# A change to a kernel

A Trainium2 kernel in raw Bass. Each change is traced through the code before it is run; then its result is given, and at the end why.

## The inputs

The reference program's inputs, by name, type and shape:

~~~text
x: float32 [32, 100, 256]
ctx_1024: float32 [32, 361, 256]
L0_attn_Wq_down: float32 [256, 1024]
L0_attn_Wk_down: float32 [256, 1024]
L0_attn_Wv_down: float32 [256, 1024]
L0_attn_Wq_up_c: float32 [64, 8]
L0_attn_Wq_up_e: float32 [64, 8]
L0_attn_Wk_up_c: float32 [64, 8]
L0_attn_Wk_up_e: float32 [64, 8]
L0_attn_Wv_up: float32 [64, 16]
L0_attn_Wc: float32 [256, 256]
L0_xattn_Wq: float32 [256, 256]
L0_xattn_bq: float32 [256]
L0_xattn_Wk: float32 [256, 256]
L0_xattn_bk: float32 [256]
L0_xattn_Wv: float32 [256, 256]
L0_xattn_bv: float32 [256]
L0_xattn_Wo: float32 [256, 256]
L0_xattn_bo: float32 [256]
L0_ffn_gate_w: float32 [64, 256]
L0_ffn_gate_b: float32 [64]
L0_ffn_w1: float32 [64, 176, 256]
L0_ffn_w2: float32 [64, 256, 176]
L0_ffn_w3: float32 [64, 176, 256]
L0_ffn_ws1: float32 [352, 256]
L0_ffn_ws2: float32 [256, 352]
L0_ffn_ws3: float32 [352, 256]
L1_attn_Wq: float32 [256, 256]
L1_attn_bq: float32 [256]
L1_attn_Wk: float32 [256, 256]
L1_attn_bk: float32 [256]
L1_attn_Wv: float32 [256, 256]
L1_attn_bv: float32 [256]
L1_attn_Wo: float32 [256, 256]
L1_attn_bo: float32 [256]
L1_xattn_Wqkv: float32 [768, 256]
L1_xattn_Wout: float32 [256, 256]
L1_xattn_b_out: float32 [256]
L1_xattn_Wgate: float32 [256, 256]
L1_xattn_b_gate: float32 [256]
L1_xattn_gamma: float32 [256]
L1_xattn_beta: float32 [256]
L1_ffn_norm1_w: float32 [256]
L1_ffn_w1: float32 [1024, 256]
L1_ffn_act_scale: float32 [1]
L1_ffn_act_bias: float32 [1]
L1_ffn_norm2_w: float32 [1024]
L1_ffn_w2: float32 [256, 1024]
~~~

## The kernel

This version passes the check below. Parts that the changes do not touch are left out, as marked.

~~~python
from contextlib import ExitStack
import numpy as np
import concourse.bass as bass
from concourse import mybir
F32 = mybir.dt.float32
F32R = mybir.dt.float32r
BF16 = mybir.dt.bfloat16
U32 = mybir.dt.uint32
ALU = mybir.AluOpType
ACT = mybir.ActivationFunctionType
AXIS_X = mybir.AxisListType.X
T = 100
D = 256
P = 128
KC = D // P
HEADS = 16
DH = D // HEADS
# ... lines 18 to 26 left out
    def before(i, u, j=0, steps=1):
# ... lines 28 to 51 left out
    def sb(self, name, shape, dt=F32):
        return self.ctx.enter_context(self.nc.sbuf_tensor(f"{self.stage}_{name}", shape, dt))
# ... lines 54 to 85 left out
        self.wo = self.keep("wo", [P, KC, D], w["L0_xattn_Wo"].rearrange(kp, p=P))
# ... lines 87 to 115 left out
        self.wo = self.keep("wo", [P, KC, D], w["L1_woT"].rearrange(kp, p=P))
# ... lines 117 to 194 left out
def self_attention(nc, NB, x_in, x_out, w, later_weights):
# ... lines 196 to 198 left out
    with ExitStack() as ctx:
# ... lines 200 to 227 left out
        yT = s.sb("yT", [P, KC, T])
# ... lines 229 to 254 left out
        y_turned, rec_ready, y_ready = s.sem("y_turned"), s.sem("rec_ready"), s.sem("y_ready")
        yT_turned, yT_ready, o_done, r_ready = (s.sem(n) for n in ("yT_turned", "yT_ready", "o_done", "r_ready"))
# ... lines 257 to 260 left out
        with nc.Block() as block:
            @block.sync
            def _(sp):
# ... lines 264 to 269 left out
                def residual(b):
                    k = b[1] % 2
                    sp.wait_ge(r_ready, at(b, 1, -1))
                    sp.dma_start(x_res[:, k, :], x_in[b[0] * 2 + b[1]]).then_inc(res_loaded[k], 16)
# ... lines 274 to 302 left out
            def _(pe):
# ... lines 304 to 347 left out
                def turn_kq(b, half, out_between):
# ... lines 349 to 355 left out
                    elif out_between:
                        pe.wait_ge(r_ready, at(later(b, -4), 1, 1))
# ... lines 358 to 401 left out
                def attend(b):
                    k = b[1] % 2
                    pe.wait_ge(exp_ready, at(b, 1, 1))
                    pe.wait_ge(v_ready, at(b, 1, 1))
                    pe.wait_ge(y_ready, at(later(b, -1), 1, 1))
                    for j in range(G):
                        for h in range(HPG):
                            o = (h * G + j) * T
                            last = nc.tensor.matmul(C[3][32 * h:32 * h + 32, j * T:(j + 1) * T], v1[:, k, 4 * j + h, :], prob[:, o:o + T],
                                                    start=True, stop=True)
                    last.then_inc(av_done, 1)
# ... lines 413 to 417 left out
                def turn_y(b, keys_between):
                    pe.wait_ge(y_ready, at(b, 1, 1))
                    if keys_between:
                        pe.wait_ge(kqT_ready, at(later(b, 3), 2, 2))
                    else:
                        pe.wait_ge(r_ready, at(later(b, -1), 1, 1))
                    for c in range(KC):
                        last = nc.tensor.transpose(C[2][:, c * T:(c + 1) * T], y[:, c * P:(c + 1) * P], ident[:T, :T])
                    last.then_inc(yT_turned, 1)
# ... lines 427 to 461 left out
            def _(act):
# ... lines 463 to 485 left out
                def y_out(b):
                    act.wait_ge(yT_turned, at(b, 1, 1))
                    act.wait_ge(o_done, at(later(b, -1), 1, 1))
                    nc.scalar.activation(yT[:].rearrange("p c t -> p (c t)"), C[2][:, 0:KC * T], ACT.Copy).then_inc(yT_ready, 1)
# ... lines 490 to 560 left out
            def _(dve):
# ... lines 562 to 565 left out
                for sem, per in ((roped, 1), (masked_ready, 1), (max_ready, 1), (rec_ready, 1), (y_ready, 1), (r_ready, 1), (o_stats_ready, 1), (o_mv_ready, 1),
# ... lines 567 to 585 left out
                def mask(b):
                    dve.wait_ge(scored, at(b, 1, 1))
                    dve.wait_ge(max_ready, at(later(b, -1), 1, 1))
                    nc.vector.tensor_tensor(masked[:].rearrange("p h (j t) -> p h j t", t=T), A[:T, :, 0:G * T].rearrange("p h (j t) -> p h j t", t=T),
                                            later_keys[:].unsqueeze(1).unsqueeze(1).to_broadcast([T, HPG, G, T]), ALU.add).then_inc(masked_ready, 1)
# ... lines 591 to 597 left out
                def divide(b):
                    dve.wait_ge(y_turned, at(b, 1, 1))
                    heads = C[3][:T, :].rearrange("p (h d) -> p h d", d=32)
                    nc.vector.reciprocal(rec[:].unsqueeze(2), heads[:, :, DH:DH + 1]).then_inc(rec_ready, 1)
                    dve.wait_ge(rec_ready, at(b, 1, 1))
                    dve.wait_ge(yT_turned, at(later(b, -1), 1, 1))
                    nc.vector.tensor_tensor(y[:].rearrange("p (h d) -> p h d", d=DH), heads[:, :, 0:DH],
                                            rec[:].unsqueeze(2).to_broadcast([T, HEADS, DH]), ALU.mult).then_inc(y_ready, 1)
                def add_residual(b):
# ... lines 607 to 610 left out
                    nc.vector.tensor_tensor(r[:], C[2][:T, 0:D], x_res[:, k, :], ALU.add).then_inc(r_ready, 1)
                    dve.wait_ge(r_ready, at(b, 1, 1))
# ... lines 613 to 638 left out
def cross_attention_strided(nc, NB, x_in, x_out, w, src_len, slot_rows, contrib, held):
# ... lines 640 to 649 left out
    with held.ctx:
# ... lines 651 to 654 left out
        wo = held.wo
# ... lines 656 to 662 left out
        x_bo = s.sb("x_bo", [T, 2, D])
# ... lines 664 to 673 left out
        yT = s.sb("yT", [P, KC, T])
# ... lines 675 to 695 left out
        p_turned, pT_ready, av_done, rec_ready, y_ready = (s.sem(n) for n in ("p_turned", "pT_ready", "av_done", "rec_ready", "y_ready"))
        y_turned, yT_ready, o_done, xbo_ready, r_ready = (s.sem(n) for n in ("y_turned", "yT_ready", "o_done", "xbo_ready", "r_ready"))
# ... lines 698 to 709 left out
        with nc.Block() as block:
# ... lines 711 to 756 left out
            def _(pe):
# ... lines 758 to 780 left out
                def queries(b):
# ... lines 782 to 820 left out
                def mix(b):
# ... lines 822 to 824 left out
                    pe.wait_ge(r_ready, at(later(b, -1), 1, 1))
# ... lines 826 to 828 left out
                def turn_y(b):
                    pe.wait_ge(y_ready, at(b, 1, 1))
                    for c in range(KC):
                        last = nc.tensor.transpose(AV[:, c * T:(c + 1) * T], y[:, c * P:(c + 1) * P], ident[:T, :T])
                    last.then_inc(y_turned, 1)
# ... lines 834 to 906 left out
            def _(pool):
# ... lines 908 to 915 left out
                def add_bias(b):
                    k = b[1] % 2
                    pool.wait_ge(res_loaded[k], loads_of(b, 1))
                    pool.wait_ge(r_ready, at(later(b, -2), 1, 1))
                    nc.gpsimd.tensor_tensor(x_bo[:, k, :], x_res[:, k, :], bo[:], ALU.add).then_inc(xbo_ready, 1)
# ... lines 921 to 932 left out
            def _(dve):
                for sem in (k_ready, first_max, max_ready, less_ready, pT_ready, rec_ready, y_ready, r_ready, stats_ready, mv_ready, var_ready,
# ... lines 935 to 952 left out
                def keys_out(b):
                    dve.wait_ge(k_done, at(b, 1, 1))
                    dve.wait_ge(scored, at(later(b, -1), 1, 1))
                    nc.vector.tensor_tensor(kT[:], KT[:, 0:KC * KPH].rearrange("p (g s) -> p g s", s=KPH),
                                            bk[:].unsqueeze(2).to_broadcast([P, KC, KPH]), ALU.add).then_inc(k_ready, 1)
# ... lines 958 to 966 left out
                def residual(b):
                    k = b[1] % 2
                    dve.wait_ge(o_done, at(b, 1, 1))
                    dve.wait_ge(xbo_ready, at(b, 1, 1))
                    dve.wait_ge(out_ready, at(later(b, -2), 1, 1))
                    nc.vector.tensor_tensor(r[:, k, :], AV[:T, D:2 * D], x_bo[:, k, :], ALU.add).then_inc(r_ready, 1)
                def moments(b):
                    k = b[1] % 2
                    dve.wait_ge(r_ready, at(b, 1, 1))
# ... lines 976 to 984 left out
                def divide(b):
                    dve.wait_ge(av_done, at(b, 1, 1))
                    dve.wait_ge(y_ready, at(b, 1, 0))
# ... lines 988 to 990 left out
                    nc.vector.tensor_tensor(y[:].rearrange("t (n two c) -> t n two c", two=2, c=HD), products()[:, :, :, 0:HD],
                                            rec[:].unsqueeze(3).to_broadcast([T, PAIRS, 2, HD]), ALU.mult).then_inc(y_ready, 1)
# ... lines 993 to 1020 left out
def route(nc, NB, x_in, w, slot_rows, xz, held, ffn):
    NT = NB * T // P
    M = FS // HC
    with held.ctx:
# ... lines 1025 to 1070 left out
        hot_ready, chosen_ready, counted, th_ready, h1_ready, hT_ready = (s.sem(n) for n in (
# ... lines 1072 to 1085 left out
        with nc.Block() as block:
# ... lines 1087 to 1172 left out
            def _(act):
                for sem in (xT_ready, e_ready, th_ready):
# ... lines 1175 to 1186 left out
                def gates(b):
# ... lines 1188 to 1190 left out
                    nc.scalar.activation(th[:], H1[k][:HC, :], ACT.Tanh, scale=0.5).then_inc(th_ready, 1)
# ... lines 1192 to 1217 left out
            def _(dve):
# ... lines 1219 to 1250 left out
                def mark(b):
# ... lines 1252 to 1254 left out
                    nc.vector.tensor_tensor(hot[:, k], expert_no[:].unsqueeze(1).to_broadcast([P, TOPK, EXPERTS]),
                                            top_i[:, k, 0:TOPK].unsqueeze(2).to_broadcast([P, TOPK, EXPERTS]), ALU.is_equal).then_inc(hot_ready, 1)
# ... lines 1257 to 1266 left out
                def gate_hidden(b):
                    k = b[1] % 2
                    dve.wait_ge(th_ready, at(b, 1, 1))
# ... lines 1270 to 1287 left out
                def pick(b, n):
# ... lines 1289 to 1295 left out
                    ins = nc.vector.tensor_tensor(picked[:, 1 - n], hot[:, k], what.unsqueeze(1).to_broadcast([P, TOPK, EXPERTS]), ALU.mult)
# ... lines 1297 to 1315 left out
                def body(b, has):
                    now, prev = has(0), has(-1)
                    if now:
                        invert(b)
                    if prev:
# ... lines 1321 to 1323 left out
                    if prev:
# ... lines 1325 to 1328 left out
                    if prev:
# ... lines 1330 to 1332 left out
                    if prev:
# ... lines 1334 to 1338 left out
                    if prev:
# ... lines 1340 to 1342 left out
                    if prev:
# ... lines 1344 to 1346 left out
                    if prev:
# ... lines 1348 to 1372 left out
def experts(nc, NB, w, slot_rows, contrib, held):
    with held.ctx:
        s, U = held.s, held.s.U
        done, before = counts(U)
# ... lines 1377 to 1396 left out
        xT_ready, th_ready, y_ready = s.sem("xT_ready"), s.sem("th_ready"), s.sem("y_ready")
# ... lines 1398 to 1400 left out
        with nc.Block() as block:
# ... lines 1402 to 1418 left out
            def _(pool):
                with pool.Fori(0, N) as i:
                    pool.wait_ge(places_known, done(i, U - 1))
                    pool.sem_inc(places_seen, 1)
                    for u in range(U):
                        pool.wait_ge(y_ready, done(i, u))
# ... lines 1425 to 1430 left out
            def _(pe):
# ... lines 1432 to 1434 left out
                with pe.Fori(0, EXPERTS // U) as i:
                    for u in range(U):
                        pe.wait_ge(x_loaded[u], 16 * i + 16)
                        pe.wait_ge(y_ready, before(i, u))
# ... lines 1439 to 1460 left out
            def _(act):
                for sem in (xT_ready, th_ready, y_ready):
                    act.sem_inc(sem, U)
                def body(i, first):
# ... lines 1465 to 1467 left out
                    for u in range(U):
                        act.wait_ge(up_done, done(i, u))
                        nc.scalar.activation(th[:, u, :], B[u][:, 0:FE], ACT.Tanh, scale=0.5).then_inc(th_ready, 1)
                    for u in range(U):
# ... lines 1472 to 1475 left out
                        nc.scalar.activation(y[:, u, :], B[u][:, 0:D], ACT.Copy, scale=sums[:, u, 0:1]).then_inc(y_ready, 1)
# ... lines 1477 to 1480 left out
            def _(dve):
# ... lines 1482 to 1487 left out
                def read_records(i):
                    for u in range(U):
                        dve.wait_ge(x_loaded[u], 16 * i + 16)
                    dve.wait_ge(y_ready, before(i, U - 1))
                    dve.wait_ge(expert_ready, i + 1)
                    nc.vector.tensor_tensor(mine[:], x_t[:, :, CHOICE:CHOICE + TOPK], expert[:].unsqueeze(2).to_broadcast([P, U, TOPK]),
# ... lines 1494 to 1497 left out
                    nc.vector.tensor_tensor(found[:, :, 1, :], mine[:], choice_no[:].unsqueeze(1).to_broadcast([P, U, TOPK]),
# ... lines 1499 to 1509 left out
                def body(i, first):
                    read_records(i)
                    for u in range(U):
                        dve.wait_ge(th_ready, done(i, u))
# ... lines 1514 to 1525 left out
def linear_attention(nc, NB, xz, contrib, x_out, held):
    EPS = 1e-6
    NU = NB // 2
    W2T = 2 * T
    HC8 = HEADS // KC
    LINES = 2 * GROUPS * HEADS
    with held.ctx:
# ... lines 1533 to 1535 left out
        wo = held.wo
# ... lines 1537 to 1548 left out
        x_bo = s.sb("x_bo", [T, 2, 2, D])
# ... lines 1550 to 1555 left out
        wt2 = s.sb("wt2", [P, KC, LINES])
# ... lines 1557 to 1559 left out
        clipped = s.sb("clipped", [LINES // 2, T])
        ecs = s.sb("ecs", [LINES // 2, T])
        esum = s.sb("esum", [LINES // 2, 1])
        rec = s.sb("rec", [LINES // 2, 1])
# ... lines 1564 to 1570 stand in the diff
        x_o = s.sb("x_o", [T, 2, 2, D])
        spare = s.sb("spare", [T, 1])
        power = s.sb("power", [T, 4])
        ln_eps = s.sb("ln_eps", [T, 4])
# ... lines 1575 to 1582 left out
        X = [s.ps(f"X{k}", [P, 512]) for k in range(8)]
# ... lines 1584 to 1586 left out
        KEY, QUERY = 0, 1
        w_in = held.w_in
        power_set, half_set, wt_zero = (s.sem(n) for n in ("power_set", "half_set", "wt_zero"))
# ... lines 1590 to 1594 left out
        qk_done, th_ready, qk_ready, qke_ready = (s.sem(n) for n in ("qk_done", "th_ready", "qk_ready", "qke_ready"))
        v_done, v_ready, qk_turned, tok_ready = (s.sem(n) for n in ("v_done", "v_ready", "qk_turned", "tok_ready"))
# ... lines 1597 to 1601 left out
        kv_done, kv_ready, attended, g_ready, y_ready = (s.sem(n) for n in ("kv_done", "kv_ready", "attended", "g_ready", "y_ready"))
        y_turned, yT_ready, o_done, r_ready, out_ready = (s.sem(n) for n in ("y_turned", "yT_ready", "o_done", "r_ready", "out_ready"))
# ... lines 1604 to 1611 left out
        def wide(ap):
            return ap.rearrange("t two d -> t (two d)")
        def group(of, two):
            return slice(2 * HEADS * (2 * of + two), 2 * HEADS * (2 * of + two) + 2 * HEADS)
        def place(of, c):
            return 2 * c + (1 - of)
        def by_head(of):
            o = SHARES + of * (LINES // 2)
            return X[5][:T, o:o + LINES // 2].rearrange("t (two h) -> t two h", two=2)[:, :, 0:HEADS]
        with nc.Block() as block:
            @block.sync
            def _(sp):
# ... lines 1624 to 1649 left out
                periods(sp, NU, FIRST, LAST, REACH, body, 4)
                for k in range(2):
                    sp.wait_ge(stored[k], 16 * (NU // 2) + 16)
            @block.gpsimd
            def _(pool):
                for sem in (nmean_ready, var_ready, rstd_ready, shift_ready):
                    pool.sem_inc(sem, LEAD - 2)
# ... lines 1657 to 1663 stand in the diff
                nc.gpsimd.memset(power[:], -0.5).then_inc(power_set, 1)
                pool.wait_ge(power_set, 1)
                def add_halves(b, of):
                    k = b[1] % 2
# ... lines 1668 to 1693 left out
                def keep(b):
# ... lines 1695 to 1698 left out
                    pool.wait_ge(r_ready, at(later(b, -2), 1, 1))
                    nc.gpsimd.tensor_tensor(x_bo[:, k], x_3[:, k], bo[:].unsqueeze(1).to_broadcast([T, 2, D]), ALU.add).then_inc(kept, 1)
# ... lines 1701 to 1711 left out
                periods(pool, NU, FIRST, LAST, REACH, body, 4)
            @block.tensor
            def _(pe):
# ... lines 1715 to 1718 left out
                def turn_rows(b):
                    k = b[1] % 2
                    pe.wait_ge(x3_ready, at(b, 1, 1))
                    pe.wait_ge(tok_ready, at(later(b, -1), 2, 2))
                    for c in range(KC):
                        for two in range(2):
                            o = c * W2T + two * T
                            last = nc.tensor.transpose(X[0][:, o:o + T], x_3[:, k, two, c * P:(c + 1) * P], ident[:T, :T])
                    last.then_inc(x_turned, 1)
                def project(b, j):
                    half, of = divmod(j, 2)
                    o = of * D + half * P
# ... lines 1731 to 1738 stand in the diff
                    if j % 2:
                        last.then_inc(qk_done, 1)
                def values(b):
                    pe.wait_ge(v_ready, at(later(b, -1), 1, 1))
                    for two in range(2):
                        for c in range(KC):
                            last = nc.tensor.matmul(X[3][:T, two * D:(two + 1) * D], xT[:, c, two * T:(two + 1) * T], wv[:, c, :],
                                                    start=(c == 0), stop=(c == KC - 1))
                    last.then_inc(v_done, 1)
                def turn_qk(b, two):
                    k = b[1] % 2
# ... lines 1750 to 1755 stand in the diff
                            o = (1 - of) * D + c * P
                            last = nc.tensor.transpose(bank[:T, o:o + P], qk[:, k, place(of, c), two * T:(two + 1) * T], ident[:])
                    last.then_inc(qk_turned, 1)
                def against(b, column, weights, sums_of_other):
                    k = b[1] % 2
                    for c in range(KC):
                        for of in (KEY, QUERY):
                            for two in range(2):
                                columns = group(1 - of if sums_of_other else of, two)
                                last = nc.tensor.matmul(X[5][group(of, two), column:column + T], weights[:, c, columns],
                                                        qke[:, k, place(of, c), two * T:(two + 1) * T], start=(c == 0), stop=(c == KC - 1))
                    return last
                def denominators(b):
# ... lines 1769 to 1771 left out
                    pe.wait_ge(g_ready, at(later(b, -1), 1, 1))
                    against(b, DEN, wt1, False).then_inc(den_done, 1)
                def turn_inverse(b):
                    pe.wait_ge(inverted, at(b, 1, 1))
                    nc.tensor.transpose(X[5][:T, INV:INV + P], inv_h[:], ident[:]).then_inc(inv_turned, 1)
                def keys_values(b):
# ... lines 1778 to 1780 left out
                    for two in range(2):
                        for c in range(KC):
                            for h in range(GROUPS):
                                n, o = two * KC + c, c * P + 32 * h
                                last = nc.tensor.matmul(X[6][32 * h:32 * h + 32, 32 * n:32 * n + 32], tok[:, k, two, D + o:D + o + 32],
                                                        v[:, k, two, o:o + 32], start=True, stop=True)
                    last.then_inc(kv_done, 1)
                def weighted_sums(b):
                    k = b[1] % 2
                    pe.wait_ge(inv_ready, at(b, 1, 1))
                    pe.wait_ge(tok_ready, at(b, 2, 2))
                    for of in (KEY, QUERY):
                        for two in range(2):
                            last = nc.tensor.matmul(X[5][group(of, two), OWN:OWN + D], inv[:, k, group(of, two)],
                                                    tok[:, k, two, (1 - of) * D:(2 - of) * D], start=True, stop=True)
                    last.then_inc(own_done, 1)
                def turn_sums(b):
                    pe.wait_ge(own_ready, at(b, 1, 1))
                    for c in range(KC):
                        last = nc.tensor.transpose(X[5][:, TURNED + c * P:TURNED + (c + 1) * P], own_sums[:, c * P:(c + 1) * P], ident[:])
                    last.then_inc(own_turned, 1)
                def attend(b):
                    k = b[1] % 2
                    pe.wait_ge(kv_ready, at(b, 1, 1))
                    pe.wait_ge(y_ready, at(later(b, -1), 1, 1))
                    for two in range(2):
                        for c in range(KC):
                            n = two * KC + c
                            last = nc.tensor.matmul(X[7][:T, n * P:(n + 1) * P], qk[:, k, place(QUERY, c), two * T:(two + 1) * T], kv[:, two, c, :],
                                                    start=True, stop=True)
                    last.then_inc(attended, 1)
                def conserved(b):
                    pe.wait_ge(wt2_ready, at(b, 1, 1))
                    against(b, CONS, wt2, True).then_inc(cons_done, 1)
                def turn_shares(b):
                    pe.wait_ge(comp_ready, at(b, 1, 1))
                    pe.wait_ge(alloc_ready, at(b, 1, 1))
                    nc.tensor.transpose(X[5][:T, SHARES:SHARES + P], shares[:], ident[:]).then_inc(shares_turned, 1)
                def turn_y(b):
                    pe.wait_ge(y_ready, at(b, 1, 1))
                    for c in range(KC):
                        for two in range(2):
                            o = c * W2T + two * T
                            last = nc.tensor.transpose(X[6][:, o:o + T], y[:, two, c * P:(c + 1) * P], ident[:T, :T])
                    last.then_inc(y_turned, 1)
                def project_out(b, two):
# ... lines 1827 to 1836 stand in the diff
                def body(b, has):
                    now, prev, coming = has(0), has(-1), has(1)
                    if coming:
                        turn_rows(later(b, 1))
                    if now:
                        denominators(b)
                    if prev:
# ... lines 1844 to 1846 left out
                    if coming:
# ... lines 1848 to 1850 left out
                    if coming:
                        project(later(b, 1), 1)
                    if now:
                        turn_sums(b)
                    if coming:
                        project(later(b, 1), 2)
                    if now:
# ... lines 1858 to 1865 stand in the diff
                        turn_shares(b)
# ... lines 1867 to 1876 stand in the diff
            def _(act):
                for sem, per in ((x3_ready, 1), (xT_ready, 1), (th_ready, 2 * KC), (qk_ready, 1), (qke_ready, 1), (tok_ready, 2), (ecs_ready, 1),
                                 (yT_ready, 1), (out_ready, 1), (alloc_ready, 1), (inv_ready, 1), (wt2_ready, 1), (comp_ready, 1)):
                    act.sem_inc(sem, per * LEAD)
# ... lines 1881 to 1898 left out
                def rows_out(b):
                    act.wait_ge(x_turned, at(b, 1, 1))
                    act.wait_ge(v_done, at(later(b, -1), 1, 1))
                    nc.scalar.activation(xT[:].rearrange("p c t -> p (c t)"), X[0][:, 0:KC * W2T], ACT.Copy).then_inc(xT_ready, 1)
                def gates(b, half):
# ... lines 1904 to 1906 left out
                    for j in (2 * half, 2 * half + 1):
# ... lines 1908 to 1910 left out
                        nc.scalar.activation(th[:, j, :], X[1 + half][:, (j % 2) * W2T:(j % 2 + 1) * W2T], ACT.Tanh,
                                             scale=0.5, bias=b_half[:, n:n + 1]).then_inc(th_ready, 1)
                def gates_e(b):
                    k = b[1] % 2
                    act.wait_ge(th_ready, at(b, 2 * KC, 2 * KC))
# ... lines 1916 to 1921 left out
                def tokens_out(b, two):
# ... lines 1923 to 1926 left out
                    bank = X[0] if two else X[4]
                    nc.scalar.activation(tok[:, k, two, :], bank[:T, :], ACT.Copy).then_inc(tok_ready, 1)
                def inverse_out(b):
# ... lines 1930 to 1932 left out
                    act.wait_ge(g_ready, at(later(b, -2), 1, 1))
                    nc.scalar.activation(inv[:, k, :], X[5][:T, INV:INV + P], ACT.Copy).then_inc(inv_ready, 1)
                def sums_out(b):
                    act.wait_ge(own_turned, at(b, 1, 1))
                    act.wait_ge(cons_done, at(later(b, -1), 1, 1))
                    nc.scalar.activation(wt2[:].rearrange("p c n -> p (c n)"), X[5][:, TURNED:TURNED + KC * P], ACT.Copy).then_inc(wt2_ready, 1)
                def allocate(b):
# ... lines 1940 to 1943 left out
                    nc.scalar.activation(shares[LINES // 2:LINES, :], X[5][LINES // 2:LINES, CONS:CONS + T], ACT.Tanh, scale=0.5).then_inc(alloc_ready, 1)
                    act.wait_ge(rec_ready, at(b, 1, 1))
                    nc.scalar.activation(shares[0:LINES // 2, :], ecs[:], ACT.Copy, scale=rec[:]).then_inc(comp_ready, 1)
                def y_out(b):
                    act.wait_ge(y_turned, at(b, 1, 1))
                    act.wait_ge(o_done, at(later(b, -1), 1, 1))
                    nc.scalar.activation(yT[:].rearrange("p c t -> p (c t)"), X[6][:, 0:KC * W2T], ACT.Copy).then_inc(yT_ready, 1)
# ... lines 1951 to 1973 left out
                periods(act, NU, FIRST, LAST, REACH, body, 4)
            @block.vector
            def _(dve):
                for sem, per in ((v_ready, 1), (summed, 1), (sums_ready, 1), (wt1_ready, 1),
                                 (inverted, 1), (own_ready, 1), (clip_ready, 1), (rec_ready, 1), (vc_ready, 1),
                                 (kv_ready, 1), (g_ready, 1), (y_ready, 1), (r_ready, 1)):
# ... lines 1980 to 1984 left out
                def moments(b, has):
# ... lines 1986 to 1990 left out
                    if has(-3):
                        dve.wait_ge(r_ready, at(later(b, -3), 1, 1))
# ... lines 1993 to 2004 left out
                def invert(b):
                    dve.wait_ge(den_done, at(b, 1, 1))
                    dve.wait_ge(inv_turned, at(later(b, -1), 1, 1))
                    nc.vector.reciprocal(inv_h[:], X[5][:, DEN:DEN + T]).then_inc(inverted, 1)
                def mask_kv(b):
                    dve.wait_ge(kv_done, at(b, 1, 1))
                    dve.wait_ge(attended, at(later(b, -1), 1, 1))
                    own = X[6][:, 0:2 * KC * 32].rearrange("p (n d) -> p n d", d=32)
                    nc.vector.tensor_tensor(kv[:].rearrange("p two c (h d) -> p (two c) h d", d=32),
                                            own.unsqueeze(2).to_broadcast([P, 2 * KC, GROUPS, 32]),
                                            block_mask[:].rearrange("p (h d) -> p h d", d=32).unsqueeze(1).to_broadcast([P, 2 * KC, GROUPS, 32]),
                                            ALU.mult).then_inc(kv_ready, 1)
                def second_weights(b):
                    dve.wait_ge(own_done, at(b, 1, 1))
                    dve.wait_ge(own_turned, at(later(b, -1), 1, 1))
                    nc.vector.scalar_tensor_tensor(own_sums[:], X[5][:, OWN:OWN + D], EPS, own_dims[:], ALU.add, ALU.mult).then_inc(own_ready, 1)
                def first_weights(b):
                    k = b[1] % 2
                    sums = X[5][:, SUMS:SUMS + 4 * KC]
                    sums_e = X[5][:, SUMS_E:SUMS_E + 8 * KC]
# ... lines 2025 to 2029 left out
                    nc.vector.tensor_tensor(sums_e.rearrange("p (n two) -> p n two", two=2), sums.unsqueeze(2).to_broadcast([P, 4 * KC, 2]),
# ... lines 2031 to 2033 left out
                    for c in range(KC):
                        lines = wt1[:, c, :].rearrange("p (n h) -> p n h", h=HEADS)[:, :, HC8 * c:HC8 * (c + 1)]
                        last = nc.vector.tensor_tensor(lines, sums_e[:, 8 * c:8 * c + 8].unsqueeze(2).to_broadcast([P, 8, HC8]),
                                                       head_mask[:].unsqueeze(1).to_broadcast([P, 8, HC8]), ALU.mult)
                    last.then_inc(wt1_ready, 1)
# ... lines 2039 to 2053 stand in the diff
                    nc.vector.tensor_scalar(clipped[:], X[5][0:LINES // 2, CONS:CONS + T], -1.0, 1.0, ALU.max, ALU.min).then_inc(clip_ready, 1)
                def bias_values(b):
                    k = b[1] % 2
                    dve.wait_ge(v_done, at(b, 1, 1))
                    dve.wait_ge(kv_done, at(later(b, -2), 1, 1))
                    nc.vector.tensor_tensor(v[:, k], X[3][:T, :].rearrange("t (two d) -> t two d", two=2),
                                            bv[:].unsqueeze(1).to_broadcast([T, 2, D]), ALU.add).then_inc(v_ready, 1)
# ... lines 2061 to 2065 left out
                def weigh_values(b):
                    k = b[1] % 2
                    dve.wait_ge(shares_turned, at(b, 1, 1))
                    dve.wait_ge(v_ready, at(b, 1, 1))
                    heads = v[:, k].rearrange("t two (h d) -> t two h d", d=DH)
                    nc.vector.tensor_tensor(heads, heads, by_head(KEY).unsqueeze(3).to_broadcast([T, 2, HEADS, DH]), ALU.mult).then_inc(vc_ready, 1)
                def residual(b):
                    k = b[1] % 2
# ... lines 2074 to 2080 stand in the diff
                    if has(-1):
                        mask_kv(later(b, -1))
                    if has(0):
                        bias_values(b)
                        second_weights(b)
                    if has(2) or has(-3):
                        moments(b, has)
                    if has(0):
                        clip(b)
                    if has(2) or has(-3):
# ... lines 2091 to 2105 stand in the diff
                        nc.vector.tensor_reduce(six_sum[:], rows[:, 0, 1].rearrange("t e d -> t d e"), axis=AXIS_X, op=ALU.add).then_inc(second_summed, 1)
                        dve.wait_ge(second_summed, 1)
                        dve.wait_ge(xz_loaded[0], 16)
                        nc.vector.tensor_tensor(acc[:, 0, 1, :], acc[:, 0, 1, :], six_sum[:], ALU.add).then_inc(second_added, 1)
# ... lines 2110 to 2117 left out
                periods(dve, NU, FIRST, LAST, REACH, begin, 4)
def cross_attention(nc, NB, x_in, x_out, w, src_len, held):
# ... lines 2120 to 2128 left out
    with held.ctx:
# ... lines 2130 to 2151 left out
        kq = s.sb("kq", [ROWS, 2, LOTS, HEADS, 32])
        kqT = s.sb("kqT", [P, 2, G, WIDE])
        q2T = s.sb("q2T", [P, G, T])
        v1 = s.sb("v1", [ROWS, 2, NCH, HEADS, 32])
        prob = s.sb("prob", [ROWS, NCH, HEADS * T])
        oT = s.sb("oT", [P, G, T])
        rec = s.sb("rec", [T, HEADS])
        y = s.sb("y", [T, D])
        yT = s.sb("yT", [P, KC, T])
# ... lines 2161 to 2201 left out
        y_turned, rec_ready, y_ready = s.sem("y_turned"), s.sem("rec_ready"), s.sem("y_ready")
        yT_turned, yT_ready, o_done = s.sem("yT_turned"), s.sem("yT_ready"), s.sem("o_done")
        less_ready, dg_ready, th_ready, dif_ready, r_ready = (s.sem(n) for n in ("less_ready", "dg_ready", "th_ready", "dif_ready", "r_ready"))
# ... lines 2205 to 2210 left out
        with nc.Block() as block:
            @block.sync
            def _(sp):
# ... lines 2214 to 2223 left out
                def residual(b):
                    k = b[1] % 2
                    sp.wait_ge(less_ready, at(b, 1, -1))
                    sp.dma_start(x_res[:, k, :], x_in[b[0] * 2 + b[1]]).then_inc(res_loaded[k], 16)
# ... lines 2228 to 2233 left out
                def body(b, has):
                    if has(4):
                        rows(later(b, 4))
                    if has(0):
                        residual(b)
# ... lines 2239 to 2244 left out
            def _(pe):
# ... lines 2246 to 2351 left out
                def attend(b, n):
                    k = b[1] % 2
                    if n < NCH - 1:
                        pe.wait_ge(biased, at(b, NCH - 1, n + 1))
                    else:
                        pe.wait_ge(last_biased, at(b, 1, 1))
                    if n == 0:
                        pe.wait_ge(v_ready, at(b, 2, 2))
                        pe.wait_ge(oT_ready, at(later(b, -1), 1, 1))
                    rows = ROWS if n == NCH - 1 else STEP
                    for j in range(G):
                        for h in range(HPG):
                            o = (h * G + j) * T
                            last = nc.tensor.matmul(CA[32 * h:32 * h + 32, j * T:(j + 1) * T], v1[0:rows, k, n, 4 * j + h, :],
                                                    prob[0:rows, n, o:o + T], start=(n == 0 and j == 0), stop=(n == NCH - 1),
                                                    skip_group_check=True)
                    last.then_inc(av_done, 1)
# ... lines 2369 to 2377 left out
                def turn_y(b):
                    pe.wait_ge(y_ready, at(b, 1, 1))
                    for c in range(KC):
                        last = nc.tensor.transpose(C[2][:, c * T:(c + 1) * T], y[:, c * P:(c + 1) * P], ident[:T, :T])
                    last.then_inc(yT_turned, 1)
                def project_out(b):
                    pe.wait_ge(yT_ready, at(b, 1, 1))
                    for c in range(KC):
                        last = nc.tensor.matmul(C[2][:T, :], yT[:, c, :], wog[:, c, :], start=(c == 0), stop=(c == KC - 1))
# ... lines 2387 to 2435 left out
            def _(act):
# ... lines 2437 to 2480 left out
                def y_out(b):
                    act.wait_ge(yT_turned, at(b, 1, 1))
                    act.wait_ge(o_done, at(later(b, -1), 1, 1))
                    nc.scalar.activation(yT[:].rearrange("p c t -> p (c t)"), C[2][:, 0:KC * T], ACT.Copy).then_inc(yT_ready, 1)
                def gate(b):
                    act.wait_ge(dg_ready, at(b, 1, 1))
                    act.wait_ge(dif_ready, at(later(b, -1), 1, 1))
                    nc.scalar.activation(th[:], dg[:, D:2 * D], ACT.Tanh, scale=0.5).then_inc(th_ready, 1)
# ... lines 2489 to 2523 left out
            def _(pool):
# ... lines 2525 to 2557 left out
                def residual(b):
                    k = b[1] % 2
                    pool.wait_ge(res_loaded[k], loads_of(b, 1))
                    pool.wait_ge(r_ready, at(later(b, -2), 1, 1))
                    nc.gpsimd.tensor_tensor(less[:, k, 0:D], bo[:], x_res[:, k, :], ALU.subtract)
                    nc.gpsimd.tensor_tensor(twice[:, k, :], x_res[:, k, :], x_res[:, k, :], ALU.add).then_inc(less_ready, 1)
# ... lines 2564 to 2579 left out
            def _(dve):
# ... lines 2581 to 2586 left out
                nc.vector.tensor_copy(bo_wide[:], bo_col[:].unsqueeze(2).to_broadcast([P, KC, T])).then_inc(wide_ready, 1)
# ... lines 2588 to 2628 left out
                def divide(b):
                    dve.wait_ge(y_turned, at(b, 1, 1))
                    heads = C[2][:T, :].rearrange("p (h d) -> p h d", d=32)
                    nc.vector.reciprocal(rec[:].unsqueeze(2), heads[:, :, DH:DH + 1]).then_inc(rec_ready, 1)
                    dve.wait_ge(rec_ready, at(b, 1, 1))
                    dve.wait_ge(yT_turned, at(later(b, -1), 1, 1))
                    nc.vector.tensor_tensor(y[:].rearrange("p (h d) -> p h d", d=DH), heads[:, :, 0:DH],
                                            rec[:].unsqueeze(2).to_broadcast([T, HEADS, DH]), ALU.mult).then_inc(y_ready, 1)
                def differ(b):
# ... lines 2638 to 2640 left out
                    dve.wait_ge(th_ready, at(later(b, -1), 1, 1))
                    dve.wait_ge(dif_ready, at(later(b, -1), 1, 1))
                    nc.vector.tensor_tensor(dg[:], C[2][:T, :], less[:, k, :], ALU.add).then_inc(dg_ready, 1)
                def mix(b):
                    k = b[1] % 2
                    dve.wait_ge(th_ready, at(b, 1, 1))
                    nc.vector.scalar_tensor_tensor(dif[:], th[:], 1.0, dg[:, 0:D], ALU.add, ALU.mult).then_inc(dif_ready, 1)
                    dve.wait_ge(dif_ready, at(b, 1, 1))
                    nc.vector.scalar_tensor_tensor(r[:], dif[:], 0.5, twice[:, k, :], ALU.mult, ALU.add).then_inc(r_ready, 1)
                    dve.wait_ge(r_ready, at(b, 1, 1))
# ... lines 2651 to 2699 left out
def bit_ffn(nc, NB, x_in, x_out, held):
# ... lines 2701 to 2705 left out
    with held.ctx:
# ... lines 2707 to 2757 left out
        r_ready, o_stats_ready, o_mv_ready, o_var_ready, o_rstd_ready, out_ready = (s.sem(n) for n in (
# ... lines 2759 to 2764 left out
        with nc.Block() as block:
            @block.sync
            def _(sp):
# ... lines 2768 to 2773 left out
                def residual(b):
                    k = b[1] % 2
                    sp.wait_ge(r_ready, at(b, 1, -1))
                    sp.dma_start(x_res[:, k, :], x_tiles[b[0] * 2 + b[1]]).then_inc(res_loaded[k], 16)
# ... lines 2778 to 2793 left out
            def _(pool):
# ... lines 2795 to 2801 left out
                def weigh(b, has):
# ... lines 2803 to 2807 left out
                    if has(-2):
                        pool.wait_ge(r_ready, at(later(b, -2), 1, 1))
# ... lines 2810 to 2842 left out
            def _(pe):
# ... lines 2844 to 2867 left out
                def down(b):
                    k = b[1] % 2
                    pe.wait_ge(hiT_ready, at(b, 1, 1))
                    pe.wait_ge(r_ready, at(later(b, -2), 1, 1))
# ... lines 2872 to 2941 left out
            def _(dve):
                for sem in (xn_ready, hn_ready, x_max, h_max, x_scaled, h_scaled, xi_ready, hi_ready, r_ready, o_stats_ready, o_mv_ready, out_ready):
# ... lines 2944 to 2995 left out
                def residual(b, slot):
                    k = b[1] % 2
                    dve.wait_ge(y_done, at(b, 1, 1))
                    dve.wait_ge(res_loaded[k], loads_of(b, 1))
                    dve.wait_ge(backw_ready, at(b, 1, 1))
                    dve.wait_ge(out_ready, at(b, 1, 0))
                    nc.vector.scalar_tensor_tensor(r[:], Y[k][:, 0:D], backw[:, slot, 0:1], x_res[:, k, :], ALU.mult, ALU.add).then_inc(r_ready, 1)
                def moments(b):
                    dve.wait_ge(r_ready, at(b, 1, 1))
# ... lines 3005 to 3037 left out
def at(b, per, nth):
    i, off = b
    return i * (2 * per) + ((off + LEAD) * per + nth)
def later(b, d):
    return (b[0], b[1] + d)
# ... lines 3043 to 3045 left out
def periods(eng, NB, first, last, reach, body, lo=2):
# ... lines 3047 to 3057 left out
def decoder(nc, x, out, w):
    NB = x.shape[0]
# ... lines 3060 to 3182 left out
~~~

## The check

Each version is built for the chip and then run in the instruction-level simulator with its race detector on. The run must end, and the outputs must be finite and agree with the reference within bounds. A version can fail by a data race, a semaphore race, a deadlock, NaN or inf, wrong values, a read of memory that it has not written, or a refusal by the build. The simulator fills memory that was never written with NaN and refuses most reads of bytes that still belong to an earlier tile. The race detector takes semaphore waits and drains, with what follows from them, as order. Queue order serves between TensorE's matmuls and transposes, except in the row-tile case below; on another engine it does not order a compute instruction's write after an earlier compute instruction's read, whatever the distance. It also counts as data races, when nothing orders them, two engines on one PSUM bank and 32-partition quadrant, reads included; two matmuls from different row tiles of one tiling mode into one bank and quadrant; and two Pool instructions in which different Q7 cores both read or both write the same 16 partitions, the cores being counted from each operand's start partition. A wait on an engine's compute instruction covers its earlier compute instructions. Most reads of SBUF or PSUM bytes last written under another tensor's name are refused, padding included.

## Change 1, to the kernel above

~~~diff
--- before.py
+++ after.py
@@ -1564,7 +1564,7 @@
         shares = s.sb("shares", [P, T])
         v = s.sb("v", [T, 2, 2, D])
         kv = s.sb("kv", [P, 2, KC, P])
-        g = s.sb("g", [T, 2, HEADS])
+        g = s.sb("g", [T, 2, 2, HEADS])
         y = s.sb("y", [T, 2, D])
         yT = s.sb("yT", [P, KC, W2T])
         r = s.sb("r", [T, 2, 2, D])
@@ -1657,7 +1657,6 @@
                 for sem in (halved, sixth_ready, third_ready, added, kept):
                     pool.sem_inc(sem, LEAD)
                 nc.gpsimd.memset(wt1[:], 0.0).then_inc(wt_zero, 1)
-                nc.gpsimd.memset(wt2[:], 0.0).then_inc(wt_zero, 1)
                 nc.gpsimd.memset(minus[:], -1.0)
                 nc.gpsimd.memset(ln_eps[:], LN_EPS)
                 nc.gpsimd.memset(flow_eps[:], EPS)
@@ -1731,8 +1730,6 @@
                     if j == 0:
                         pe.wait_ge(xT_ready, at(b, 1, 1))
                         pe.wait_ge(th_ready, at(later(b, -1), 2 * KC, 2 * KC))
-                    if j == 2:
-                        pe.wait_ge(r_ready, at(later(b, -4), 1, 1))
                     for c in range(KC):
                         last = nc.tensor.matmul(X[1 + half][:, of * W2T:(of + 1) * W2T], wqk[:, c, o:o + P], xT[:, c, :],
                                                 start=(c == 0), stop=(c == KC - 1))
@@ -1750,6 +1747,7 @@
                     if two == 0:
                         pe.wait_ge(qk_ready, at(b, 1, 1))
                         pe.wait_ge(tok_ready, at(later(b, -1), 2, 1))
+                        pe.wait_ge(r_ready, at(later(b, -3), 1, 1))
                     bank = X[0] if two else X[4]
                     for of in (QUERY, KEY):
                         for c in range(KC):
@@ -1827,10 +1825,10 @@
                     if two == 0:
                         pe.wait_ge(yT_ready, at(b, 1, 1))
                         pe.wait_ge(r_ready, at(later(b, -1), 1, 1))
-                        if b[1] + 3 < NU:
-                            pe.wait_ge(th_ready, at(later(b, 3), 2 * KC, 2 * KC))
+                        if b[1] + 2 < NU:
+                            pe.wait_ge(tok_ready, at(later(b, 2), 2, 1))
                     for c in range(KC):
-                        last = nc.tensor.matmul(X[2][:T, two * D:(two + 1) * D], yT[:, c, two * T:(two + 1) * T], wo[:, c, :],
+                        last = nc.tensor.matmul(X[4][:T, two * D:(two + 1) * D], yT[:, c, two * T:(two + 1) * T], wo[:, c, :],
                                                 start=(c == 0), stop=(c == KC - 1))
                     if two == 1:
                         last.then_inc(o_done, 1)
@@ -1858,8 +1856,6 @@
                         conserved(b)
                     if coming:
                         project(later(b, 1), 3)
-                    if prev:
-                        attend(later(b, -1))
                     if has(-2):
                         project_out(later(b, -2), 0)
                     if now:
@@ -1867,10 +1863,13 @@
                     if has(-2):
                         project_out(later(b, -2), 1)
                     if prev:
-                        turn_y(later(b, -1))
+                        attend(later(b, -1))
                     if coming:
                         turn_qk(later(b, 1), 0)
                         turn_qk(later(b, 1), 1)
+                    if prev:
+                        turn_y(later(b, -1))
+                    if coming:
                         values(later(b, 1))
                 periods(pe, NU, FIRST, LAST, REACH, body, 4)
             @block.scalar
@@ -2039,15 +2038,15 @@
                 def gain(b):
                     k = b[1] % 2
                     dve.wait_ge(shares_turned, at(b, 1, 1))
-                    dve.wait_ge(y_ready, at(later(b, -1), 1, 1))
+                    dve.wait_ge(y_ready, at(later(b, -2), 1, 1))
                     queries = inv[:, k, LINES // 2:LINES].rearrange("t (two h) -> t two h", two=2)[:, :, 0:HEADS]
-                    nc.vector.scalar_tensor_tensor(g[:], by_head(QUERY), 1.0, queries, ALU.add, ALU.mult).then_inc(g_ready, 1)
+                    nc.vector.scalar_tensor_tensor(g[:, k], by_head(QUERY), 1.0, queries, ALU.add, ALU.mult).then_inc(g_ready, 1)
                 def scale_out(b):
                     dve.wait_ge(attended, at(b, 1, 1))
                     dve.wait_ge(g_ready, at(b, 1, 1))
                     dve.wait_ge(y_turned, at(later(b, -1), 1, 1))
                     nc.vector.tensor_tensor(y[:].rearrange("t two (h d) -> t (two h) d", d=DH), X[7][:T, :].rearrange("t (n d) -> t n d", d=DH),
-                                            wide(g[:]).unsqueeze(2).to_broadcast([T, 2 * HEADS, DH]), ALU.mult).then_inc(y_ready, 1)
+                                            wide(g[:, b[1] % 2]).unsqueeze(2).to_broadcast([T, 2 * HEADS, DH]), ALU.mult).then_inc(y_ready, 1)
                 def clip(b):
                     dve.wait_ge(cons_done, at(b, 1, 1))
                     dve.wait_ge(ecs_ready, at(later(b, -1), 1, 1))
@@ -2074,7 +2073,7 @@
                     dve.wait_ge(o_done, at(b, 1, 1))
                     dve.wait_ge(kept, at(b, 1, 1))
                     dve.wait_ge(out_ready, at(later(b, -2), 1, 1))
-                    nc.vector.tensor_tensor(r[:, k], X[2][:T, :].rearrange("t (two d) -> t two d", two=2), x_bo[:, k], ALU.add).then_inc(r_ready, 1)
+                    nc.vector.tensor_tensor(r[:, k], X[4][:T, :].rearrange("t (two d) -> t two d", two=2), x_bo[:, k], ALU.add).then_inc(r_ready, 1)
                 def body(b, has):
                     if has(0):
                         invert(b)
@@ -2091,15 +2090,14 @@
                         aggregate(b, has)
                     if has(0):
                         compete(b)
+                        weigh_values(b)
+                        gain(b)
+                    if has(-2):
+                        residual(later(b, -2))
                     if has(-1):
                         scale_out(later(b, -1))
-                    if has(0):
-                        weigh_values(b)
-                        gain(b)
                     if has(1):
                         first_weights(later(b, 1))
-                    if has(-2):
-                        residual(later(b, -2))
                 def begin(b, has):
                     if b[1] == FIRST:
                         dve.wait_ge(rows_loaded[0], 16)
~~~

### Trace

1. The diff, hunk by hunk.
 - `g` grows from `[T, 2, HEADS]` to `[T, 2, 2, HEADS]`: 128 to 256 bytes per partition.
 - The Pool `memset` of `wt2` goes, with one increment of `wt_zero`.
 - `project` at `j == 2` loses `r_ready` of b-4 (bank X[2]).
 - `turn_qk` at `two == 0` gains `r_ready` of b-3 (bank X[4]).
 - `project_out` waits `tok_ready` of b+2, nth 1, where it waited `th_ready` of b+3; its output moves from X[2] to X[4].
 - PE body: `attend(b-1)` goes behind `project_out(b-2, 1)`, and `turn_y(b-1)` behind `turn_qk(b+1)`.
 - `gain` and `scale_out` index `g` by parity; `gain` waits `y_ready` of b-2 instead of b-1.
 - `residual` reads X[4].
 - DVE body: `weigh_values`, `gain`, `residual(b-2)`, `scale_out(b-1)`, `first_weights(b+1)`.

2. `g`. `g[:, k]` is `[T, 2, HEADS]`, so `wide`'s "t two d" fits. Unit 4 writes slot 0; its previous reader is `scale_out(2)`, whose increment is `y_ready`. `gain(4)` waits `y_ready` at(later(b,-2),1,1), exactly that completion. `scale_out(3)` then reads slot 1 after `g_ready` of 3. For unit 0 the wait is LEAD-1, and DVE's opening loop primes `y_ready` with LEAD. No stale slot arises.

3. `wt2` without its memset. Does any byte stay unwritten? GROUPS is P/32 = 4, as 32-row heads at `32 * h` show, so LINES = 2*4*16 = 128 and a partition holds KC*128 = 256 elements. `sums_out` writes `wt2[:].rearrange("p c n -> p (c n)")` from KC*P = 256 columns on all 128 partitions. `turn_sums` fills those columns with two full 128-row transposes. `conserved` reads after `wt2_ready`. Every byte is written first, under its own name.

4. `wt_zero` now reaches 1, not 2. A waiter for 2 would hang. The printed lines hold the declaration and the `wt1` increment and no wait on it; `begin`'s tail and parts of `first_weights` are left out. Nothing printed requires the second count. This stays a risk.

5. Bank X[2]. After the move its printed PE writer is `project` with half 1. At `j == 0` the wait `th_ready` at(later(b,-1), 2*KC, 2*KC) covers all four tanh reads of the previous unit, both banks. Since `residual` no longer reads X[2], the dropped `r_ready` of b-4 protected nothing that remains there.

6. Bank X[4]. `bank = X[0] if two else X[4]`, so the half with `two == 0` is in X[4], and the first `tok_ready` count of a unit is its evacuation, if `tokens_out` runs half 0 first, as nth 1 in the old `turn_qk` wait also takes. Iteration b = 4: `project_out(2, 0)` waits `tok_ready` of unit 4, nth 1, so Scalar has left X[4]; it also waits `r_ready` of 1. `residual(2)` waits `o_done` of 2. `turn_qk(5, 0)` waits `r_ready` of 5-3 = 2, so DVE has left the bank. `tokens_out(5, 0)` follows that transpose. At iteration 5 `project_out(3, 0)` waits `tok_ready` of 5. The cycle is closed in both directions, and Scalar and DVE never hold X[4] together.

7. Edges. First: `project_out(0)` at b = 2 waits tok of 2, written at b = 1; `turn_qk(0)` waits `r_ready` LEAD-2, below the priming. Last: b' = NU-2 skips the tok wait; `project_out(NU-3)` already waited unit NU-1, and `r_ready` of NU-3 covers the DVE read.

8. `start=(c == 0)` for `two == 1` clears written-bits of the bank, but the `two == 0` group has ended and nothing accumulates on it afterwards. The transposes of `turn_qk` overwrite. As the Trainium skill's PSUM page states, `first_mm` clears bits and not data, so both halves survive until `residual`.

9. Does the new `tok_ready` wait deadlock? `weighted_sums(b)` waits `tok_ready` at(b,2,2), and its sums must precede `turn_sums(b)`, which is ahead of `project_out(b-2, 0)` in the PE queue. The count is therefore already met.

10. Does `turn_qk`'s `r_ready` wait deadlock? DVE reaches `residual(b-2)` after `weigh_values` and `gain`, which need `shares_turned(b)`, issued earlier on PE, and `y_ready(b-2)`, a DVE increment of the last iteration. `o_done(b-2)` is earlier on PE. `scale_out(b-1)`, which needs `attended(b-1)`, comes after `residual`. `kept(b-2)` comes from Pool, whose body is left out. No cycle among printed lines.

11. `turn_y(b-1)` behind `turn_qk(b+1)`: `turn_qk` waits `qk_ready(b+1)`. Were Scalar's `y_out(b-1)` issued ahead of the work giving `qk_ready(b+1)`, the two queues would block. Likewise `attend(b-1)` is now behind `turn_shares(b)`, which needs `allocate(b)`; a write of `qk` for b+1 waiting on `attended(b-1)` ahead of `allocate(b)` would block. Scalar's body is left out, so neither is shown; `project_out` formerly waited only `th_ready(b+1)` there.

12. X[6] and X[7]. `turn_y(b-1)` overwrites X[6] read by `mask_kv(b-1)`; `attend(b-1)` waits `kv_ready(b-1)` earlier on PE. `attend` waits `y_ready(b-2)` for X[7]. `y` is rewritten after `y_turned(b-2)`; `yT` after `o_done(b-2)`. All hold.

13. X[5]. Does the earlier `gain` open a conflict? `denominators(b+1)` waits `g_ready(b)`, and `weigh_values(b)` precedes `gain(b)` on DVE, so that wait covers both reads. `first_weights(b+1)` also touches X[5], and `denominators` needs its `wt1` (the wait itself is in left-out lines). `inverse_out` waits `g_ready` of b-2 for `inv`, unchanged and still after the read.

14. Weighing. The riskiest new access is `project_out` into X[4], closed before by `tok_ready` of b+2 nth 1 and after by `turn_qk`'s `r_ready` of b-3. The remaining doubt is a hang through Scalar's unseen order or an unseen `wt_zero` wait. The printed lines show no fault; the forecast is a pass.

Verdict before the run: it passes the check (chance of passing: 69 in 100).

### Result

The version passed the check. It also gave the right result on a Trainium2 chip.

## Why change 1 passed

A near version deadlocked:

~~~text
DeadlockException: Deadlock detected!
simulate(): machine quiescent with 30 timeline(s) still parked — deadlock:
  Core 0: DVE waits for an instruction of its own.
  The program has branches, so an instruction said to be still to come may never run.
  Core 0: DVE is stuck at I-7816 (TensorScalarPtr, kernel.py:2043): la_y_ready (Sem160) is 4 and must be >= 5. DVE I-7820 (TensorTensor, kernel.py:2048) would add 1, but comes
~~~

From that version to this one:

~~~diff
--- before.py
+++ after.py
@@ -1565,5 +1565,5 @@
         v = s.sb("v", [T, 2, 2, D])
         kv = s.sb("kv", [P, 2, KC, P])
-        g = s.sb("g", [T, 2, HEADS])
+        g = s.sb("g", [T, 2, 2, HEADS])
         y = s.sb("y", [T, 2, D])
         yT = s.sb("yT", [P, KC, W2T])
@@ -2039,7 +2039,7 @@
                     k = b[1] % 2
                     dve.wait_ge(shares_turned, at(b, 1, 1))
-                    dve.wait_ge(y_ready, at(later(b, -1), 1, 1))
+                    dve.wait_ge(y_ready, at(later(b, -2), 1, 1))
                     queries = inv[:, k, LINES // 2:LINES].rearrange("t (two h) -> t two h", two=2)[:, :, 0:HEADS]
-                    nc.vector.scalar_tensor_tensor(g[:], by_head(QUERY), 1.0, queries, ALU.add, ALU.mult).then_inc(g_ready, 1)
+                    nc.vector.scalar_tensor_tensor(g[:, k], by_head(QUERY), 1.0, queries, ALU.add, ALU.mult).then_inc(g_ready, 1)
                 def scale_out(b):
                     dve.wait_ge(attended, at(b, 1, 1))
@@ -2047,5 +2047,5 @@
                     dve.wait_ge(y_turned, at(later(b, -1), 1, 1))
                     nc.vector.tensor_tensor(y[:].rearrange("t two (h d) -> t (two h) d", d=DH), X[7][:T, :].rearrange("t (n d) -> t n d", d=DH),
-                                            wide(g[:]).unsqueeze(2).to_broadcast([T, 2 * HEADS, DH]), ALU.mult).then_inc(y_ready, 1)
+                                            wide(g[:, b[1] % 2]).unsqueeze(2).to_broadcast([T, 2 * HEADS, DH]), ALU.mult).then_inc(y_ready, 1)
                 def clip(b):
                     dve.wait_ge(cons_done, at(b, 1, 1))
~~~

The change puts `gain(b)` ahead of `scale_out(later(b, -1))` in the DVE body. The place where that could most easily break is `g`: `gain(b)` writes it before `scale_out` of the previous unit has read it. One buffer would force `gain(b)` to wait for `y_ready` of b-1, and only `scale_out(b-1)`, now later on the same queue, adds that count.

The near version did this. Its message names the pair: the `scalar_tensor_tensor` of `gain` is stuck with `la_y_ready` at 4 where 5 is needed, and the instruction that would add 1 is the `tensor_tensor` of `scale_out`, also on DVE; "DVE waits for an instruction of its own".

Here `g` is `[T, 2, 2, HEADS]`, `gain` writes `g[:, k]`, and the wait is `dve.wait_ge(y_ready, at(later(b, -2), 1, 1))`. `scale_out(b-2)` was issued in the previous trip, so the count can arrive, and it is the last reader of that parity slot. `scale_out(b-1)` reads `g[:, b[1] % 2]`, the other slot.

The deciding rule comes from code and message: an in-order queue cannot wait for an increment that its own later instruction makes. Shortening the wait without the second slot would let `gain(b)` overwrite values still to be read (not run).

The trace in hindsight. The forecast was right. Step 2 holds the deciding fact, the two-slot `g` with the b-2 wait, and step 10 adds that `y_ready(b-2)` is "a DVE increment of the last iteration". Neither says that a b-1 wait would now block DVE on itself, and step 14 ranks X[4] as the riskiest access instead.

Step 3 says "GROUPS is P/32 = 4, as 32-row heads at `32 * h` show"; the value 4 is inferred, though the `shares[LINES // 2:LINES, :]` slices in a P-row tile agree with it.

The pass settles for the simulator the doubts of steps 4 and 11, the lower `wt_zero` count and Scalar's order; both rested on left-out lines. Step 6's order of `tokens_out` halves and step 10's `kept` rested on them too. No printed false words were found.

To carry over. When a consumer is moved behind the next unit's producer on the same engine queue, check that the producer's reuse wait names a unit already consumed earlier on that queue, and that the buffer has a slot for each unit then live.
